# A change to a kernel

A Trainium2 kernel in raw Bass. Each change is traced through the code before it is run; then its result is given, and at the end why.

## The inputs

From the reference program:

~~~python
kernel_name = 'mk_conv_seq_d2_conv_nchw96_2a3662'
~~~

The reference program's inputs, by name, type and shape:

~~~text
x: float32 [32, 96, 56, 56]
L0_conv_conv_w: float32 [96, 1, 7, 7]
L0_conv_conv_b: float32 [96]
L0_conv_ln_g: float32 [96]
L0_conv_ln_b: float32 [96]
L0_conv_w1: float32 [96, 384]
L0_conv_b1: float32 [384]
L0_conv_w2: float32 [384, 96]
L0_conv_b2: float32 [96]
L0_conv_layer_scale: float32 [96, 1, 1]
L1_conv_gamma: float32 [96]
L1_conv_beta: float32 [96]
L1_conv_alpha: float32 []
L1_conv_ln1_g: float32 [96]
L1_conv_ln1_b: float32 [96]
L1_conv_in_proj_w: float32 [96, 384]
L1_conv_conv_w: float32 [192, 1, 3, 3]
L1_conv_conv_b: float32 [192]
L1_conv_x_proj_w: float32 [4, 38, 192]
L1_conv_dt_w: float32 [4, 192, 6]
L1_conv_dt_b: float32 [4, 192]
L1_conv_A_logs: float32 [768, 16]
L1_conv_Ds: float32 [768]
L1_conv_outnorm_g: float32 [192]
L1_conv_outnorm_b: float32 [192]
L1_conv_out_proj_w: float32 [192, 96]
~~~

## The kernel

This version passes the check below. Parts that the changes do not touch are left out, as marked.

~~~python
from contextlib import ExitStack
import concourse.bass as bass
from concourse import mybir
F32 = mybir.dt.float32
F32R = mybir.dt.float32r
ALU = mybir.AluOpType
ACT = mybir.ActivationFunctionType
C = 96
H = W = 56
PIX = H * W
ROWS = 8
RT = ROWS * W
NR = H // ROWS
STEPS = 2 * NR
# ... lines 15 to 22 left out
CS = 8
WPX = CS * CS
NWX = W // CS
WPI = (H // CS) * NWX
TW = 8
TOK = TW * WPX
DN = 2 * C
NS = 16
RK = 6
JB = 64
NJ = DN // JB
NQ = 2
MQ = NS // NQ
STEP = 1024
SPU = TW * JB * MQ // STEP
PHASE_J = [0, 0, 1, 2, 1, 2]
PHASE_H = [0, 1, 0, 0, 1, 1]
LAST_UNIT = [1, 4, 5]
UPP = len(PHASE_J)
SPP = UPP * SPU
UNITS = 2 * UPP
# ... lines 44 to 50 stand in the diff
SP_LEAST = 2.0 ** -80
NSLOT = 3
def rev(ap, n):
    return ap[:, n - 1::-1]
# ... lines 55 to 58 left out
def layer0(nc, x, conv_w, conv_b, ln_g, ln_b, w1, b1, w2, b2, layer_scale, gamma, beta, alpha, act_d, base_d):
    NB = x.shape[0]
    ctx = ExitStack()
    with ctx:
        def sb(name, shape, dt=F32):
            return ctx.enter_context(nc.sbuf_tensor(name, shape, dt))
# ... lines 65 to 128 left out
        chain = sem("chain")
# ... lines 130 to 134 left out
        with nc.Block() as block:
            @block.sync
            def _(sp):
# ... lines 138 to 155 left out
            def _(pool):
# ... lines 157 to 197 left out
            def _(pe):
# ... lines 199 to 267 left out
            def _(act):
# ... lines 269 to 322 left out
            def _(dve):
# ... lines 324 to 332 left out
                nc.vector.tensor_tensor(cw[:], eye4[:].unsqueeze(1).broadcast_to([128, 3 * PCOLS, 32]),
                                        cw_t[:].rearrange("p a d -> p (a d)").unsqueeze(2).broadcast_to(
                                            [128, 3 * PCOLS, 32]), ALU.mult).then_inc(w_built, 1)
                nc.vector.tensor_scalar(w1g[:], w1_s[:], vec[:, 1:2], None, ALU.mult).then_inc(w_built, 1)
                nc.vector.tensor_tensor(lsb[:], vec[:, 3:4], vec[:, 4:5], ALU.mult).then_inc(w_built, 1)
# ... lines 338 to 345 left out
                def conv_below(i, s, some):
# ... lines 347 to 351 left out
                    for q in some:
# ... lines 353 to 360 left out
                        if q < 2:
                            if rows < ROWS:
                                nc.vector.memset(whole[:, rows:ROWS, :], 0.0)
                            nc.vector.tensor_scalar(dst, src, weight, None, ALU.mult).then_inc(tap_done, 1)
                        else:
                            dve.wait_ge(tap_done, (i * STEPS + s) * len(dtaps) + q - 1)
                            nc.vector.scalar_tensor_tensor(dst, src, weight, dst, ALU.mult, ALU.add).then_inc(tap_done, 1)
# ... lines 368 to 380 left out
                def normalise(n):
                    dve.wait_ge(rstd_done, n + 1)
                    nc.vector.tensor_tensor(xn[:], cen_p[:, 0:RT], rstd[:], ALU.mult).then_inc(xn_done, 1)
                def add_image(i, par, r):
# ... lines 385 to 395 left out
                    if r == NR - 1:
                        b = i * 2 + par
                        last.then_inc(chain, 1)
                        dve.wait_ge(chain, b * 2 + 1)
                        nc.vector.tensor_copy(scale[:, par, 0:1], vec[:, 5:6])
                        nc.vector.bn_aggr(mv[:], stats[:]).then_inc(mv_done, 1)
                def finish(i, par):
                    b = i * 2 + par
                    dve.wait_ge(istd_done, b + 1)
                    nc.vector.tensor_tensor(scale[:, par, 0:1], scale[:, par, 0:1], istd[:, 1:2],
                                            ALU.mult).then_inc(chain, 1)
                    dve.wait_ge(chain, b * 2 + 2)
# ... lines 408 to 411 left out
                    nc.vector.scalar_tensor_tensor(mixed[:, par, :], acted[:, par, :], vec[:, 7:8], mixed[:, par, :],
                                                   ALU.mult, ALU.add).then_inc(based, 1)
                every = range(len(dtaps))
                def body(i, first=False, last=False):
                    for s in range(STEPS):
                        more = s + 2 < STEPS or not last
                        ahead = (i, s + 2) if s + 2 < STEPS else (i + 1, s + 2 - STEPS)
                        if more:
                            conv_below(*ahead, every[:CUT])
                        if not (last and s == STEPS - 1):
                            normalise(i * STEPS + s + 1)
                        if more:
                            conv_below(*ahead, every[CUT:])
                        if not first and s % NR == 0:
                            dve.wait_ge(stored[s // NR], i * 32)
                        add_image(i, s // NR, s % NR)
                        if more:
                            add_below(*ahead)
                        if s == 0 and not first:
# ... lines 431 to 438 left out
                body(0, first=True)
                if NB // 2 > 2:
                    with dve.Fori(1, NB // 2 - 1, 1) as i:
                        body(i)
                body(NB // 2 - 1, last=True)
                finish(NB // 2 - 1, 1)
ROW_ONE, ROW_B, ROW_C = RK, 16, 32
# ... lines 446 to 462 stand in the diff
         24: (1, 1, 1), 26: (1, 1, 2), 28: (1, 1, 3),
         36: (2, 0, 0), 38: (2, 0, 1), 41: (2, 0, 2), 42: (2, 0, 3), 45: (2, 1, 0)}
S_YE = {14: (0, 0, 0), 26: (0, 0, 1), 30: (0, 0, 2), 38: (0, 1, 0), 2: (-1, 1, 1), 6: (-1, 1, 2)}
LAG = 6
def layer1(nc, ln_g, ln_b, in_w, conv_w, conv_b, xproj_w, dt_w, dt_b, A_logs, Ds, on_g, on_b, out_w, alpha,
           act_d, base_d, cd, out, NT):
    ctx = ExitStack()
    with ctx:
        def sb(name, shape, dt=F32):
            return ctx.enter_context(nc.sbuf_tensor(name, shape, dt))
# ... lines 473 to 479 left out
        dt_l = sb("dt_l", [128, 2, NJ, 128])
        xp_l = sb("xp_l", [128, 2, NJ, 128])
# ... lines 482 to 487 left out
        cw_t = sb("cw_t1", [C, 2 * NJ, 3])
        cw = sb("cw1", [C, 2 * NJ * 3, 32])
# ... lines 490 to 492 left out
        dsk = sb("dsk", [JB, 4, NJ])
        dsum = sb("dsum", [JB, NJ])
        skip_l = sb("skip_l", [JB, NJ, JB])
        og = sb("og", [128, 2])
        ob = sb("ob", [128, 2])
        lng = sb("lng", [C, 2])
        alp = sb("alp", [C, 1])
        one_row = sb("one_row", [128, 1])
        eps1 = sb("eps1", [128, 1])
        ones = sb("ones", [128, 1])
        resets = sb("resets", [128, TW])
        ones_up = sb("ones_up", [128, 1])
        a_neg = sb("a_neg", [128, 4 * NJ, MQ])
        xa = sb("xa", [C, TOK])
        res = xa
        xc = sb("xc", [C, TOK])
        sq = sb("sq1", [128, TOK])
        xi = sb("xi", [128, 2, TOK])
        xs = sb("xs", [C, 2 * NJ, TOK])
        u = sb("u", [128, NJ, TOK])
# ... lines 513 to 517 left out
        dd = sb("dd", [128, 2, TOK])
        dl = sb("dl", [128, NJ, 2, TOK])
        du_t = sb("du_t", [128, NJ, TOK])
        dg = sb("dg", [128, 2, SPU, STEP])
        cc = sb("cc", [128, 2, SPU, STEP])
        state = sb("state", [128, NSLOT, TW, MQ * WPX])
        ye0 = sb("ye0", [128, NJ, TOK])
        yf = sb("yf", [128, 2, TOK])
# ... lines 526 to 534 left out
        pp_ready, pp_read = sem("pp_ready"), sem("pp_read")
        (act_in, ln_done, rs_done, shifts, u_done, z_done) = [
            sem(n + "_1") for n in "act_in ln_done rs_done shifts u_done z_done".split()]
        (sp_exp, sp_ln, sp_act, sp_prod, sp_min, dl_done, hd_done, reset_done) = [
            sem(n + "_1") for n in "sp_exp sp_ln sp_act sp_prod sp_min dl_done hd_done reset_done".split()]
        dl_in = [sem(f"dl_in{j}") for j in range(NJ)]
        cd_in = [sem(f"cd_in{f}") for f in range(2)]
        cc_in = [[sem(f"cc_in{h}{s}") for s in range(SPU)] for h in range(2)]
        (bt_ready, dg_done, dbu_ready, da_done, scan_done, hc_done, ysum_done, ye_done) = [
            sem(n + "_1") for n in "bt_ready dg_done dbu_ready da_done scan_done hc_done ysum_done ye_done".split()]
# ... lines 545 to 551 left out
        STORES = TW * 16
        def later(t):
            return not (isinstance(t, int) and t == 0)
        def has(t):
            return 0 <= t < NT if isinstance(t, int) else True
        def uses_before(b, name):
            at = [n for n, _ in PP].index(name)
            ahead = sum(off == 1 for _, off in PP)
            if isinstance(b, int) and b <= 0:
                if b < 0:
                    return sum(off == 1 for _, off in PP[:at])
                return ahead + sum(off >= 0 for _, off in PP[:at])
            start = ahead + sum(off >= 0 for _, off in PP)
            if isinstance(b, int) and b == NT - 1:
                return start + (b - 1) * len(PP) + sum(off <= 0 for _, off in PP[:at])
            if isinstance(b, int) and b == NT:
                whole = start + (NT - 2) * len(PP) + sum(off <= 0 for _, off in PP)
                return whole + sum(off < 0 for _, off in PP[:at])
# ... lines 570 to 575 stand in the diff
        def steps_before(T, f, of_phase):
# ... lines 577 to 584 stand in the diff
            @block.sync
            def _(sp):
                loads = []
                def load(dst, src):
                    loads.append(sp.dma_start(dst, src).then_inc(wl, 16))
# ... lines 590 to 594 left out
                with nc.allow_non_contiguous_dma(reason="small weights, once"):
                    for q in range(NQ):
                        load(a_neg[JB * q:JB * q + JB, :, :],
                             A_logs.rearrange("(g c) n -> c g n", c=JB)[:, :, MQ * q:MQ * q + MQ])
# ... lines 599 to 601 left out
                    load(dsk[:], Ds.rearrange("(k j c) -> c k j", c=JB, j=NJ))
                    for part, (rows, first) in enumerate(PARTS):
                        its = slice(first, first + rows)
# ... lines 605 to 625 left out
                def load_base(b):
                    T = b - 1
                    if has(b + 1):
                        sp.wait_ge(pp_ready, uses_before(b, "cen") + 1)
# ... lines 630 to 633 left out
                def store(b):
# ... lines 635 to 646 left out
                    sp.wait_ge(pp_read, uses_before(b, "yout") + 1)
# ... lines 648 to 650 left out
                def shift_rows(b):
                    sp.wait_ge(pp_read, uses_before(b, "xin1") + 1)
# ... lines 653 to 659 left out
                def both_halves(T, f, j):
                    sp.wait_ge(reset_done, chain(T, f, j) + 1)
                    for h in range(2):
                        for q in range(NQ):
                            sp.dma_start(dl[JB * q:JB * q + JB, j, h, :],
                                         dd[JB * h:JB * h + JB, 0, :]).then_inc(dl_in[j], 16)
                def c_out(b, f):
                    sp.wait_ge(pp_read, uses_before(b, f"xd{f}") + 1)
                    for h in range(2):
                        for q in range(NQ):
                            top = JB * h + ROW_C + MQ * q
                            sp.dma_start(cd[f, h, q].rearrange("s v m t -> m (s v) t"),
                                         xd[top:top + MQ, f, :].rearrange("m (w t) -> m w t", t=WPX)
                                         ).then_inc(cd_in[f], 16)
                def c_rows(T, f, h, s):
                    phase = T * 2 + f
                    if h == 0 and s == 0:
                        sp.wait_ge(cd_in[f], T * CDS + CDS)
                    if later(phase):
                        sp.wait_ge(hc_done, phase * SPP + (LAST_OF_H[h] * SPU + s + 1 - SPP))
                    for q in range(NQ):
                        sp.dma_start(cc[JB * q:JB * q + JB, h, s, :],
                                     cd[f, h, q, s].rearrange("v m t -> (v m t)").partition_broadcast(JB)
# ... lines 683 to 709 stand in the diff
                        else:
# ... lines 711 to 724 stand in the diff
                with sp.Fori(1, NT - 2, 1) as b:
                    body(b)
                body(NT - 2)
                body(NT - 1)
# ... lines 729 to 731 left out
            def _(pool):
                def fill_diag(dst, base, pattern, fill=1.0):
                    return nc.gpsimd.affine_select(out=dst, in_=dst, compare_op=ALU.not_equal, fill=fill, base=base,
                                                   pattern=pattern, channel_multiplier=1)
# ... lines 736 to 742 stand in the diff
                pool.wait_ge(consts, n)
                fill_diag(center[:], 0, [[-1, C]], fill=1.0 - 1.0 / C).then_inc(consts, 1)
                fill_diag(ident[:], 0, [[-1, 128]]).then_inc(consts, 1)
                n += 2
# ... lines 747 to 758 left out
                assert n == N_CONSTS
                def times_c(b, p):
                    f, _, h, slot, s = unit(p)
                    pool.wait_ge(scan_done, b * STEPS1 + p + 1)
                    if p % SPP < 2 * SPU:
                        pool.wait_ge(cc_in[h][s], (b * 2 + f + 1) * CCS)
                    its = state[:, slot, 2 * s:2 * s + 2, :].rearrange("p v x -> p (v x)")
                    nc.gpsimd.tensor_tensor(its, its, cc[:, h, s, :], ALU.mult).then_inc(hc_done, 1)
                def product(T, f, j):
                    pool.wait_ge(sp_act, chain(T, f, j) + 1)
                    nc.gpsimd.tensor_tensor(sp_y[:], sp_y[:], sp_w[:], ALU.mult).then_inc(sp_prod, 1)
                def step_size(T, f, j):
                    c = chain(T, f, j)
                    pool.wait_ge(sp_min, c + 1)
                    if j > 0:
                        pool.wait_ge(dl_in[j - 1], (T * 2 + f + 1) * DUPS)
                    elif later(T * 2 + f):
                        pool.wait_ge(dl_in[NJ - 1], (T * 2 + f) * DUPS)
                    nc.gpsimd.tensor_tensor(dd[:, 0, :], sp_r[:], sp_y[:], ALU.add).then_inc(dl_done, 1)
# ... lines 778 to 793 stand in the diff
                    nc.gpsimd.tensor_tensor(yf[:], yf[:], z[:], ALU.mult).then_inc(g_done, 1)
                def body(b):
# ... lines 796 to 810 stand in the diff
                body(0)
                with pool.Fori(1, NT - 1, 1) as b:
                    body(b)
# ... lines 814 to 816 left out
            def _(pe):
                pe.wait_ge(wl, N_WLOADS * 16)
                pe.wait_ge(consts, N_CONSTS)
# ... lines 820 to 822 left out
                for part, (rows, first) in enumerate(PARTS):
                    last = nc.tensor.matmul(pp[0:rows, 2 + part:3 + part], in_l[:, DN + first:DN + first + rows],
# ... lines 825 to 827 left out
                def inputs(T, p):
                    f, j, h, _, s = unit(p)
                    phase = T * 2 + f
                    if not (isinstance(T, int) and T == 0 and p < 2):
                        pe.wait_ge(scan_done, T * STEPS1 + p - 1)
# ... lines 833 to 839 stand in the diff
                        for q in range(NQ):
                            nc.tensor.matmul(dbu[p % 2][JB * q:JB * q + JB, TOK * v:TOK * v + TOK],
                                             du_t[its, j, 128 * s + JB * h:128 * s + JB * h + JB],
                                             dg[its, h, s, TOK * q:TOK * q + TOK],
                                             start=True, stop=True).then_inc(dbu_ready, 1)
                def sum_states(T, p):
                    f, j, h, slot, s = unit(p)
                    bank = yb[(j + f) % 2]
                    if s == 0:
                        pe.wait_ge(hc_done, T * STEPS1 + p + SPU)
                    if s == 0 and h == 0 and (later(T) or 3 * f + j > 1):
                        pe.wait_ge(ye_done, T * (2 * NJ) + 3 * f + j - 1)
                    for m in (2 * s, 2 * s + 1):
                        src = state[:, slot, :, m * WPX:m * WPX + WPX]
                        last = nc.tensor.matmul(bank[JB * (m % 2):JB * (m % 2) + JB, :].rearrange("p (w t) -> p w t", t=WPX),
                                                mask[:], src[:, ::-1, ::-1] if h else src,
                                                start=h == 0 and m < 2, stop=h == 1 and m >= MQ - 2)
# ... lines 857 to 859 left out
                def b_columns(T, f):
                    phase = T * 2 + f
                    pe.wait_ge(pp_read, uses_before(T - 1, f"xd{f}") + 1)
                    if later(phase):
                        pe.wait_ge(dg_done, phase * (2 * SPU))
# ... lines 865 to 868 left out
                def free_bank(b, name):
                    before = uses_before(b, name)
                    if not (isinstance(before, int) and before == 0):
                        pe.wait_ge(pp_read, before)
                def center_x(b):
# ... lines 874 to 876 left out
                    nc.tensor.matmul(pp[0:C, :], center[:], xa[:], start=True, stop=True).then_inc(pp_ready, 1)
                def var_x(b):
                    free_bank(b, "var")
                    nc.tensor.matmul(pp[0:C, :], mean[:], sq[0:C, :], start=True, stop=True).then_inc(pp_ready, 1)
                def x_in(b, m):
                    free_bank(b, f"xin{m}")
                    nc.tensor.matmul(pp[0:C, :], in_g[:, C * m:C * m + C], xc[:], start=True,
                                     stop=True).then_inc(pp_ready, 1)
                def conv(b, part):
# ... lines 886 to 888 left out
                    for d in (1, 0, 2):
                        a, c = max(0, 1 - d), CS - max(0, d - 1)
                        for q in range(4 - 2 * part):
                            cb = 4 * part + q
                            last = nc.tensor.matmul(windows(pp[32 * q:32 * q + 32, :])[:, :, :, a:c], cw[:, 3 * cb + d, :],
                                                    windows(xs[:, 2 * (cb % 3) + cb // 3, :])[:, :, :, a + d - 1:c + d - 1],
                                                    start=d == 1, stop=d == 2)
                    last.then_inc(pp_ready, 1)
                def x_dbl(b, f):
                    free_bank(b, f"xd{f}")
                    pe.wait_ge(u_done, b + 2)
                    for j in range(NJ):
                        last = nc.tensor.matmul(pp[:], xp_l[0:JB, f, j, :], u[0:JB, j, :], start=j == 0, stop=j == NJ - 1)
                    last.then_inc(pp_ready, 1)
                def gate_in(b, part):
                    rows, channel = PARTS[part]
                    free_bank(b, f"z{part}")
                    nc.tensor.matmul(pp[0:rows, :], in_g[:, DN + channel:DN + channel + rows], xc[:],
                                     start=True, stop=True).then_inc(pp_ready, 1)
# ... lines 908 to 915 stand in the diff
                        last = nc.tensor.transpose(pp[:, 128 * s:128 * s + 128], dd[:, 1, 128 * s:128 * s + 128], ident[:])
                    last.then_inc(pp_ready, 1)
                def y_whole(b, part):
                    T = b - 1
                    free_bank(b, f"yf{part}")
                    pe.wait_ge(ye_done, T * (2 * NJ) + 5 + part)
# ... lines 922 to 925 left out
                    last.then_inc(pp_ready, 1)
                def y_mean(b):
                    free_bank(b, "ymean")
                    for part, (rows, _) in enumerate(PARTS):
                        last = nc.tensor.matmul(pp[:], mean_y[0:rows, :], yf[0:rows, part, :], start=part == 0, stop=part == 1)
                    last.then_inc(pp_ready, 1)
                def y_var(b):
                    free_bank(b, "yvar")
                    pe.wait_ge(ysq_done, b)
                    for part, (rows, _) in enumerate(PARTS):
                        last = nc.tensor.matmul(pp[:], mean_y[0:rows, :], ye0[0:rows, 1 + part, :], start=part == 0,
                                                stop=part == 1)
                    last.then_inc(pp_ready, 1)
                def y_out(b):
                    free_bank(b, "yout")
                    pe.wait_ge(g_done, b)
                    for part, (rows, _) in enumerate(PARTS):
                        last = nc.tensor.matmul(pp[0:C, :], out_l[0:rows, part, :], yf[0:rows, part, :], start=part == 0,
                                                stop=part == 1)
                    last.then_inc(pp_ready, 1)
                def front(b, p):
                    if has(b + 1):
                        if p == S_CEN:
                            center_x(b)
                        if p == S_VAR:
                            var_x(b)
                        if p in S_XIN:
                            x_in(b, S_XIN.index(p))
                        if p in S_CONV:
                            conv(b, S_CONV.index(p))
                        if p in S_XD:
                            x_dbl(b, S_XD.index(p))
                        if p in S_Z:
                            gate_in(b, S_Z.index(p))
                    if has(b - 1):
                        if p in S_YF:
                            y_whole(b, S_YF.index(p))
                        if p == S_YMEAN:
                            y_mean(b)
                        if p == S_YVAR:
# ... lines 966 to 978 stand in the diff
                            b_columns(b + 1 - f, f)
                def body(b):
                    for p in range(STEPS1):
                        if p < STEPS1 - 1 and has(b):
                            inputs(b, p + 1)
                        if p == STEPS1 - 1 and has(b + 1):
# ... lines 985 to 987 left out
                        if p < LAG and has(b - 1):
                            sum_states(b - 1, p - LAG + STEPS1)
# ... lines 990 to 997 left out
            def _(act):
                act.wait_ge(wl, N_WLOADS * 16)
                act.wait_ge(consts, N_CONSTS)
# ... lines 1001 to 1010 left out
                def decays(T, p):
# ... lines 1012 to 1015 left out
                    if later(T) or U >= NSLOT:
                        act.wait_ge(ysum_done, (T * UNITS + U - NSLOT) * SPU + s + 1)
                    k = f + 2 * h
                    for m in (2 * s, 2 * s + 1):
                        nc.scalar.activation(state[:, slot, :, m * WPX:m * WPX + WPX],
                                             dl[:, j, h, :].rearrange("p (w t) -> p w t", t=WPX), ACT.Exp,
                                             scale=a_neg[:, k * NJ + j, m:m + 1]).then_inc(da_done, 1)
                def squares(b):
                    act.wait_ge(pp_ready, uses_before(b, "cen") + 1)
                    nc.scalar.activation(xc[:], pp[0:C, :], ACT.Copy)
                    nc.scalar.activation(sq[0:C, :], pp[0:C, :], ACT.Square).then_inc(pp_read, 1)
                def x_scale(b):
                    act.wait_ge(pp_ready, uses_before(b, "var") + 1)
                    nc.scalar.activation(sq[0:C, :], pp[0:C, :], ACT.Ln, bias=eps1[0:C, 0:1]).then_inc(ln_done, 1)
                    act.wait_ge(ln_done, b + 2)
                    nc.scalar.activation(pp[0:C, :], sq[0:C, :], ACT.Exp, scale=-0.5).then_inc(rs_done, 1)
                def x_in(b, m):
                    act.wait_ge(pp_ready, uses_before(b, f"xin{m}") + 1)
                    nc.scalar.activation(xi[0:C, m, :], pp[0:C, :], ACT.Identity, bias=xbias[:, m:m + 1]).then_inc(pp_read, 1)
                def conv_out(b, part):
                    act.wait_ge(pp_ready, uses_before(b, f"cv{part}") + 1)
                    js = (0, 1) if part == 0 else (2,)
                    if has(b) and later(b + 1):
                        act.wait_ge(hd_done, chain(b, 1, js[-1]) + 1)
                        act.wait_ge(ysum_done, (b * UNITS + PHASE_J.index(js[-1])) * SPU + 1)
# ... lines 1041 to 1045 left out
                    last.then_inc(pp_read, 1)
                def conv_silu(b):
                    act.wait_ge(pp_read, uses_before(b, "cv1") + 1)
                    nc.scalar.activation(u[:], u[:], ACT.Silu).then_inc(u_done, 1)
                def gate_silu(b):
                    act.wait_ge(pp_read, uses_before(b - 1, "z1") + 1)
# ... lines 1052 to 1054 left out
                def xd_out(b, f):
                    act.wait_ge(pp_ready, uses_before(b, f"xd{f}") + 1)
# ... lines 1057 to 1064 left out
                    last.then_inc(pp_read, 1)
                def gate_in(b, part):
                    rows, _ = PARTS[part]
                    act.wait_ge(pp_ready, uses_before(b, f"z{part}") + 1)
                    nc.scalar.activation(zi[0:rows, part, :], pp[0:rows, :], ACT.Identity,
                                         bias=zbias[0:rows, part:part + 1]).then_inc(pp_read, 1)
                def softplus(b, f, j):
                    c = chain(b + 1 - f, f, j)
                    use = uses_before(b, f"s{f}{j}")
                    act.wait_ge(pp_ready, use + 1)
                    if later(c):
                        act.wait_ge(dl_done, c)
                    nc.scalar.activation(sp_a[:], pp[:], ACT.Abs)
                    nc.scalar.activation(sp_r[:], pp[:], ACT.Relu).then_inc(pp_read, 1)
                    act.wait_ge(pp_read, use + 1)
                    nc.scalar.activation(sp_y[:], sp_a[:], ACT.Exp, scale=-1.0).then_inc(sp_exp, 1)
                def logarithms(T, f, j):
                    c = chain(T, f, j)
                    act.wait_ge(sp_exp, c + 1)
                    nc.scalar.activation(sp_w[:], sp_y[:], ACT.Ln, scale=SP_B, bias=ones[:, 0:1]).then_inc(sp_ln, 1)
# ... lines 1085 to 1092 stand in the diff
                    nc.scalar.activation(du_t[:, j, :], pp[:], ACT.Copy).then_inc(pp_read, 1)
                def y_bank(T, f, j):
                    act.wait_ge(ysum_done, (T * UNITS + UPP * f + LAST_UNIT[j] + 1) * SPU)
                    if f == 1 and j == 0 and has(T + 1):
                        act.wait_ge(shifts, (T + 2) * SHIFTS)
# ... lines 1098 to 1103 stand in the diff
                    rows, _ = PARTS[part]
                    act.wait_ge(pp_ready, uses_before(b, f"yf{part}") + 1)
                    nc.scalar.activation(yf[0:rows, part, :], pp[0:rows, :], ACT.Copy).then_inc(pp_read, 1)
                def y_squares(b):
                    act.wait_ge(pp_read, uses_before(b, "ymean") + 1)
                    nc.scalar.activation(ye0[:, 1:3, :], yf[:], ACT.Square).then_inc(ysq_done, 1)
                def y_scale(b):
                    act.wait_ge(pp_ready, uses_before(b, "yvar") + 1)
# ... lines 1112 to 1114 left out
                def y_affine(b, part):
                    rows, _ = PARTS[part]
                    act.wait_ge(pp_read, uses_before(b, "yvar") + 1)
                    nc.scalar.activation(yf[0:rows, part, :], yf[0:rows, part, :], ACT.Identity,
                                         scale=og[0:rows, part:part + 1], bias=ob[0:rows, part:part + 1]).then_inc(yaff_done, 1)
                def body(b):
                    for p in range(STEPS1):
                        if p < STEPS1 - SPU and has(b):
# ... lines 1123 to 1138 stand in the diff
                                y_bank(b + back, f, j)
                        if has(b - 1):
                            if p in S_YF:
                                y_whole(b, S_YF.index(p))
# ... lines 1143 to 1148 left out
                        if has(b + 1):
                            if p == S_CEN:
                                squares(b)
                            if p == S_VAR:
                                x_scale(b)
                            if p in S_XIN:
                                x_in(b, S_XIN.index(p))
                            if p in S_CONV:
                                conv_out(b, S_CONV.index(p))
                            if p in S_XD:
                                xd_out(b, S_XD.index(p))
                            if p in S_Z:
                                gate_in(b, S_Z.index(p))
                        if p == S_SILU:
# ... lines 1163 to 1174 left out
            def _(dve):
                dve.wait_ge(wl, N_WLOADS * 16)
                dve.wait_ge(consts, N_CONSTS)
                nc.vector.tensor_scalar(in_g[:], in_l, lng[:, 0:1], None, ALU.mult)
                nc.vector.tensor_tensor(cw[:], eye3[:].unsqueeze(1).broadcast_to([C, 6 * NJ, 32]),
                                        cw_t[:].rearrange("p b x -> p (b x)").unsqueeze(2).broadcast_to([C, 6 * NJ, 32]),
                                        ALU.mult)
                nc.vector.tensor_reduce(dsum[:], dsk[:].rearrange("p k j -> p j k"), mybir.AxisListType.X, ALU.add).then_inc(wfold, 1)
                dve.wait_ge(wfold, 1)
                nc.vector.tensor_tensor(skip_l[:], mask[0:JB, :].unsqueeze(1).broadcast_to([JB, NJ, JB]),
                                        dsum[:].unsqueeze(2).broadcast_to([JB, NJ, JB]), ALU.mult).then_inc(wfold, 1)
                dve.wait_ge(a_exp_done, 1)
                nc.vector.tensor_scalar(a_neg[:], a_neg[:], A_LEAST, -1.0, ALU.max, ALU.mult).then_inc(a_built, 1)
                def diagonals(T, f, h, s):
                    phase = T * 2 + f
                    dve.wait_ge(bt_ready, phase + 1)
                    if later(phase):
                        dve.wait_ge(dbu_ready, phase * (SPP * 4) + (LAST_OF_H[h] * SPU + s + 1 - SPP) * 4)
                    nc.vector.tensor_tensor(dg[:, h, s, :].rearrange("p (n t) -> p n t", t=JB),
                                            b_t[:, 2 * NS * s + NS * h:2 * NS * s + NS * h + NS].unsqueeze(2).broadcast_to(
                                                [128, NS, JB]),
                                            mask[:].unsqueeze(1).broadcast_to([128, NS, JB]), ALU.mult).then_inc(dg_done, 1)
                def scan(b, p):
                    _, _, _, slot, s = unit(p)
                    if s == 0:
                        dve.wait_ge(da_done, (b * UNITS + p // SPU + 1) * MQ)
                    dve.wait_ge(dbu_ready, (b * STEPS1 + p + 1) * 4)
                    its = state[:, slot, 2 * s:2 * s + 2, :].rearrange("p v x -> p (v x)")
                    nc.vector.tensor_tensor_scan(its, its, dbu[p % 2][:], 0.0, ALU.mult, ALU.add).then_inc(scan_done, 1)
                def lesser(T, f, j):
# ... lines 1205 to 1216 stand in the diff
                def take_mean(b):
                    dve.wait_ge(pp_ready, uses_before(b, "ymean") + 1)
                    for part, (rows, _) in enumerate(PARTS):
                        last = nc.vector.tensor_tensor(yf[0:rows, part, :], yf[0:rows, part, :], pp[0:rows, :], ALU.subtract)
                    last.then_inc(pp_read, 1)
                def scale_y(b):
                    dve.wait_ge(yrs_done, b)
                    for part, (rows, _) in enumerate(PARTS):
                        last = nc.vector.tensor_tensor(yf[0:rows, part, :], yf[0:rows, part, :], pp[0:rows, :], ALU.mult)
                    last.then_inc(pp_read, 1)
                def output(b):
                    dve.wait_ge(pp_ready, uses_before(b, "yout") + 1)
                    dve.wait_ge(base_in, b * 16)
                    nc.vector.scalar_tensor_tensor(res[:], pp[0:C, :], alp[:, 0:1], res[:], ALU.mult,
                                                   ALU.add).then_inc(pp_read, 1)
                def body(b):
                    for p in range(STEPS1):
                        if p in BUILD:
                            ahead, h, s = BUILD[p]
                            if has(b + ahead // 2):
                                diagonals(b + ahead // 2, ahead % 2, h, s)
                        if has(b + 1) and p == S_NORM:
                            normalise(b)
                        if has(b - 1):
                            if p == S_TAKEN:
                                take_mean(b)
                            if p == S_SCALED:
# ... lines 1244 to 1257 stand in the diff
                    body(b)
                body(NT - 1)
                body(NT)
_L0 = ["conv_w", "conv_b", "ln_g", "ln_b", "w1", "b1", "w2", "b2", "layer_scale"]
_L1 = ["ln1_g", "ln1_b", "in_proj_w", "conv_w", "conv_b", "x_proj_w", "dt_w", "dt_b", "A_logs", "Ds", "outnorm_g",
       "outnorm_b", "out_proj_w"]
def program(nc, ap, out):
# ... lines 1265 to 1270 left out
    cd = nc.dram_tensor("cd", (2, 2, NQ, SPU, 2, MQ, WPX), F32, kind="Internal").ap()
# ... lines 1272 to 1287 left out
~~~

## The check

Each version is built for the chip and then run in the instruction-level simulator with its race detector on. The run must end, and the outputs must be finite and agree with the reference within bounds. A version can fail by a data race, a semaphore race, a deadlock, NaN or inf, wrong values, a read of memory that it has not written, or a refusal by the build. The simulator fills memory that was never written with NaN and refuses most reads of bytes that still belong to an earlier tile. The race detector takes semaphore waits and drains, with what follows from them, as order. Queue order serves between TensorE's matmuls and transposes, except in the row-tile case below; on another engine it does not order a compute instruction's write after an earlier compute instruction's read, whatever the distance. It also counts as data races, when nothing orders them, two engines on one PSUM bank and 32-partition quadrant, reads included; two matmuls from different row tiles of one tiling mode into one bank and quadrant; and two Pool instructions in which different Q7 cores both read or both write the same 16 partitions, the cores being counted from each operand's start partition. A wait on an engine's compute instruction covers its earlier compute instructions. Most reads of SBUF or PSUM bytes last written under another tensor's name are refused, padding included.

## Change 1, to the kernel above

~~~diff
--- before.py
+++ after.py
@@ -44,7 +44,7 @@
 STEPS1 = 2 * SPP
 LAST_OF_H = [3, 5]
 LNEPS = 1e-5
-RESET = 2.0 ** 90
+ROOT_RESET = 2.0 ** 45
 A_LEAST = 1e-20
 SP_B, SP_P = 5 / 6, 0.6
 SP_SHIFT = 2.0 ** -21
@@ -446,17 +446,17 @@
 N_WLOADS = 4 + 2 + 3 + 1 + 4 * 2 + 2 * 2 * NJ * 5
 N_CONSTS = 28
 PARTS = [(2 * JB, 0), (JB, 2 * JB)]
-PP = [("cen", 1), ("var", 1), ("s10", 0), ("yf0", -1), ("yf1", -1), ("ymean", -1), ("s11", 0), ("d10", 0),
-      ("xin0", 1), ("xin1", 1), ("yvar", -1), ("s12", 0), ("cv0", 1), ("d11", 0), ("yout", -1), ("d12", 0),
-      ("cv1", 1), ("xd0", 1), ("xd1", 1), ("s00", 1), ("z0", 1), ("z1", 1), ("s01", 1), ("d00", 1),
-      ("s02", 1), ("d01", 1), ("d02", 1)]
-S_CEN, S_VAR, S_NORM = 1, 2, 3
+PP = [("cen", 1), ("yf0", -1), ("s10", 0), ("var", 1), ("d02", 0), ("yf1", -1), ("ymean", -1), ("s11", 0), ("d10", 0),
+      ("xin0", 1), ("xin1", 1), ("yvar", -1), ("s12", 0), ("d11", 0), ("cv0", 1), ("d12", 0), ("cv1", 1),
+      ("xd0", 1), ("xd1", 1), ("s00", 1), ("z0", 1), ("z1", 1), ("yout", -1), ("s01", 1), ("d00", 1),
+      ("s02", 1), ("d01", 1)]
+S_CEN, S_VAR, S_NORM = 1, 5, 7
 S_YF, S_YMEAN, S_TAKEN, S_YSQ, S_YVAR, S_SCALED, S_AFFINE, S_GATED, S_YOUT, S_OUT = (
-    [6, 7], 9, 10, 11, 14, 15, [16, 17], 18, 21, 22)
-S_XIN, S_CONV, S_SILU, S_XD, S_Z = [12, 13], [17, 24], 25, [27, 29], [33, 34]
-CHAIN = {5: (1, 0), 10: (1, 1), 16: (1, 2), 31: (0, 0), 36: (0, 1), 41: (0, 2)}
-DUT = {11: (1, 0), 19: (1, 1), 23: (1, 2), 37: (0, 0), 43: (0, 1), 47: (0, 2)}
-L_LOG, L_PROD, L_MIN, L_SUM, L_U, L_RESET = 1, 2, 3, 4, 5, 6
+    [3, 8], 9, 11, 12, 15, 17, [19, 20], 21, 34, 36)
+S_XIN, S_CONV, S_SILU, S_XD, S_Z = [13, 14], [21, 26], 27, [28, 29], [32, 33]
+CHAINS = [(4, 1, 0), (11, 1, 1), (18, 1, 2), (31, 0, 0), (38, 0, 1), (45, 0, 2)]
+DUT = {12: (0, 1, 0), 20: (0, 1, 1), 25: (0, 1, 2), 40: (1, 0, 0), 47: (1, 0, 1), 7: (0, 0, 2)}
+L_LOG, L_PROD, L_MIN, L_U = 1, 2, 5, 5
 S_BT = {8: 1, 32: 0}
 BUILD = {0: (0, 1, 1), 2: (0, 1, 2), 4: (0, 1, 3),
          12: (1, 0, 0), 14: (1, 0, 1), 17: (1, 0, 2), 18: (1, 0, 3), 21: (1, 1, 0),
@@ -570,6 +570,9 @@
             return b * len(PP) + (start - len(PP) + at)
         def tile_of(b, name):
             return b + dict(PP)[name]
+        def turned_by(T, f, j):
+            name = f"d{f}{j}"
+            return uses_before(T - dict(PP)[name], name)
         def unit(p):
             f, of_phase = p // SPP, p % SPP // SPU
             return f, PHASE_J[of_phase], PHASE_H[of_phase], p // SPU % NSLOT, p % SPU
@@ -577,8 +580,13 @@
             return T * STEPS1 + f * SPP + of_phase * SPU
         def chain(T, f, j):
             return T * (2 * NJ) + f * NJ + j
-        def chains_at(p, lag):
-            return [CHAIN[p - lag]] if p - lag in CHAIN else []
+        def chains_at(b, p, lag):
+            due = []
+            for first, f, j in CHAINS:
+                T = b + 1 - f - (first + lag) // STEPS1
+                if (first + lag) % STEPS1 == p and has(T):
+                    due.append((T, f, j))
+            return due
         def in_order(ap, f):
             return ap if f == 0 else turned(ap)
         with nc.Block() as block:
@@ -683,27 +691,34 @@
                                      ).then_inc(cc_in[h][s], 16)
                 def body(b):
                     if has(b):
-                        for s in range(1, SPU):
-                            c_rows(b, 0, 1, s)
+                        c_rows(b, 0, 1, 1)
                     if has(b - 1):
                         load_base(b)
                     if has(b):
+                        c_rows(b, 0, 1, 2)
+                        c_rows(b, 0, 1, 3)
+                        both_halves(b, 0, 2)
                         both_halves(b, 1, 0)
+                        c_rows(b, 1, 0, 0)
                     if has(b + 1):
                         shift_rows(b)
                     if has(b):
-                        c_rows(b, 1, 0, 0)
-                        c_rows(b, 1, 0, 1)
+                        for s in range(1, SPU):
+                            c_rows(b, 1, 0, s)
                         both_halves(b, 1, 1)
-                        c_rows(b, 1, 0, 2)
-                        c_rows(b, 1, 0, 3)
+                        c_rows(b, 1, 1, 0)
+                        c_rows(b, 1, 1, 1)
                         both_halves(b, 1, 2)
-                        c_rows(b, 1, 1, 0)
+                        c_rows(b, 1, 1, 2)
+                        c_rows(b, 1, 1, 3)
+                    if has(b + 1):
+                        c_out(b, 0)
                     if has(b - 1):
                         store(b)
-                    if has(b):
-                        for s in range(1, SPU):
-                            c_rows(b, 1, 1, s)
+                    if has(b + 1):
+                        both_halves(b + 1, 0, 0)
+                        c_rows(b + 1, 0, 0, 0)
+                        c_rows(b + 1, 0, 0, 1)
                     if has(b + 2):
                         if has(b - 1):
                             sp.wait_ge(stored, b * STORES)
@@ -711,14 +726,11 @@
                             sp.wait_ge(pp_ready, uses_before(b, "cen") + 1)
                         load_act(b + 2)
                     if has(b + 1):
-                        c_out(b, 0)
-                        both_halves(b + 1, 0, 0)
-                        for s in range(SPU):
-                            c_rows(b + 1, 0, 0, s)
+                        c_rows(b + 1, 0, 0, 2)
+                        c_rows(b + 1, 0, 0, 3)
                         c_out(b, 1)
                         both_halves(b + 1, 0, 1)
                         c_rows(b + 1, 0, 1, 0)
-                        both_halves(b + 1, 0, 2)
                 load_act(0)
                 body(-1)
                 body(0)
@@ -736,7 +748,7 @@
                 n = 0
                 for buf, v in ((dt_l, 0.0), (xp_l, 0.0), (center, -1.0 / C), (mean, 1.0 / C), (mean_y, 1.0 / DN),
                                (eye3, 0.0), (ident, 0.0), (mask, 0.0), (pick_b, 0.0), (one_row, 0.0), (eps1, LNEPS),
-                               (ones, 1.0), (resets, RESET), (ones_up, 1.0 + SP_SHIFT), (xs, 0.0), (yf, 0.0),
+                               (ones, 1.0), (resets, ROOT_RESET), (ones_up, 1.0 + SP_SHIFT), (xs, 0.0), (yf, 0.0),
                                (zi, 0.0)):
                     nc.gpsimd.memset(buf[:], v).then_inc(consts, 1)
                     n += 1
@@ -778,16 +790,23 @@
                 def times_u(T, f, j):
                     c = chain(T, f, j)
                     pool.wait_ge(dl_done, c + 1)
-                    made = T if f == 1 else T - 1
                     if j > 0:
-                        pool.wait_ge(pp_ready, uses_before(made, f"d{f}{j - 1}") + 1)
-                    elif later(T * 2 + f):
-                        pool.wait_ge(pp_ready, uses_before(T - 1, f"d{1 - f}{NJ - 1}") + 1)
+                        pool.wait_ge(pp_ready, turned_by(T, f, j - 1) + 1)
+                    elif f == 1:
+                        pool.wait_ge(pp_ready, turned_by(T, 0, NJ - 1) + 1)
+                    elif later(T):
+                        pool.wait_ge(pp_ready, turned_by(T - 1, 1, NJ - 1) + 1)
                     if f == 0:
                         nc.gpsimd.tensor_tensor(dd[:, 1, :], dd[:, 0, :], u[:, j, :], ALU.mult).then_inc(hd_done, 1)
                     else:
                         nc.gpsimd.tensor_tensor(windows(dd[:, 1, :]), windows(dd[:, 0, :]), turned(u[:, j, :]),
                                                 ALU.mult).then_inc(hd_done, 1)
+                def reset(T, f, j):
+                    phase = T * 2 + f
+                    pool.wait_ge(hd_done, chain(T, f, j) + 1)
+                    if later(phase):
+                        pool.wait_ge(da_done, phase * (UPP * MQ) + (LAST_UNIT[j] + 1 - UPP) * MQ)
+                    nc.gpsimd.tensor_tensor(dd[:, 0, 0::WPX], resets[:], resets[:], ALU.mult).then_inc(reset_done, 1)
                 def gate(T):
                     pool.wait_ge(yaff_done, T * 2 + 2)
                     pool.wait_ge(z_done, T + 1)
@@ -796,15 +815,12 @@
                     for p in range(STEPS1):
                         if has(b):
                             times_c(b, p)
-                        for f, j in chains_at(p, L_PROD):
-                            if has(b + 1 - f):
-                                product(b + 1 - f, f, j)
-                        for f, j in chains_at(p, L_SUM):
-                            if has(b + 1 - f):
-                                step_size(b + 1 - f, f, j)
-                        for f, j in chains_at(p, L_U):
-                            if has(b + 1 - f):
-                                times_u(b + 1 - f, f, j)
+                        for T, f, j in chains_at(b, p, L_PROD):
+                            product(T, f, j)
+                        for T, f, j in chains_at(b, p, L_U):
+                            step_size(T, f, j)
+                            times_u(T, f, j)
+                            reset(T, f, j)
                         if p == S_GATED and has(b - 1):
                             gate(b - 1)
                 body(-1)
@@ -833,7 +849,7 @@
                     if p % SPP < 2 * SPU:
                         pe.wait_ge(dg_done, phase * (2 * SPU) + h * SPU + s + 1)
                     if s == 0 and h == 0:
-                        pe.wait_ge(pp_read, uses_before(T if f == 1 else T - 1, f"d{f}{j}") + 1)
+                        pe.wait_ge(pp_read, turned_by(T, f, j) + 1)
                     pe.sem_inc(inputs_due, 1)
                     for v in range(2):
                         its = slice(JB * v, JB * v + JB)
@@ -908,8 +924,7 @@
                 def steps_of(b, f, j):
                     free_bank(b, f"s{f}{j}")
                     nc.tensor.matmul(pp[:], dt_l[:, f, j, :], xd[:, f, :], start=True, stop=True).then_inc(pp_ready, 1)
-                def inputs_turned(b, f, j):
-                    T = b + 1 - f
+                def inputs_turned(b, T, f, j):
                     free_bank(b, f"d{f}{j}")
                     pe.wait_ge(hd_done, chain(T, f, j) + 1)
                     for s in range(SPU):
@@ -966,13 +981,12 @@
                             y_var(b)
                         if p == S_YOUT:
                             y_out(b)
-                    for f, j in chains_at(p, 0):
-                        if has(b + 1 - f):
-                            steps_of(b, f, j)
+                    for _, f, j in chains_at(b, p, 0):
+                        steps_of(b, f, j)
                     if p in DUT:
-                        f, j = DUT[p]
-                        if has(b + 1 - f):
-                            inputs_turned(b, f, j)
+                        ahead, f, j = DUT[p]
+                        if has(b + ahead):
+                            inputs_turned(b, b + ahead, f, j)
                     if p in S_BT:
                         f = S_BT[p]
                         if has(b + 1 - f):
@@ -1085,8 +1099,8 @@
                     nc.scalar.activation(sp_a[:], sp_y[:], ACT.Ln, bias=ones_up[:, 0:1])
                     act.wait_ge(sp_ln, c + 1)
                     nc.scalar.activation(sp_w[:], sp_w[:], ACT.Exp, scale=-SP_P).then_inc(sp_act, 1)
-                def inputs_turned(b, f, j):
-                    phase = (b + 1 - f) * 2 + f
+                def inputs_turned(b, T, f, j):
+                    phase = T * 2 + f
                     act.wait_ge(pp_ready, uses_before(b, f"d{f}{j}") + 1)
                     if later(phase):
                         act.wait_ge(dbu_ready, phase * (SPP * 4) + (LAST_UNIT[j] + 1 - UPP) * (SPU * 4))
@@ -1098,6 +1112,8 @@
                     if f == 0:
                         nc.scalar.activation(ye0[:, j, :], yb[j % 2][:], ACT.Copy).then_inc(ye_done, 1)
                     else:
+                        if j == 2 and has(T + 2):
+                            act.wait_ge(rs_done, T + 3)
                         dst = xi[:, j, :] if j < 2 else sq[:]
                         nc.scalar.activation(windows(dst), turned(yb[(j + 1) % 2][:]), ACT.Copy).then_inc(ye_done, 1)
                 def y_whole(b, part):
@@ -1123,16 +1139,14 @@
                             decays(b, p + SPU)
                         if p >= STEPS1 - SPU and has(b + 1):
                             decays(b + 1, p + SPU - STEPS1)
-                        for f, j in chains_at(p, 0):
-                            if has(b + 1 - f):
-                                softplus(b, f, j)
-                        for f, j in chains_at(p, L_LOG):
-                            if has(b + 1 - f):
-                                logarithms(b + 1 - f, f, j)
+                        for _, f, j in chains_at(b, p, 0):
+                            softplus(b, f, j)
+                        for T, f, j in chains_at(b, p, L_LOG):
+                            logarithms(T, f, j)
                         if p in DUT:
-                            f, j = DUT[p]
-                            if has(b + 1 - f):
-                                inputs_turned(b, f, j)
+                            ahead, f, j = DUT[p]
+                            if has(b + ahead):
+                                inputs_turned(b, b + ahead, f, j)
                         if p in S_YE:
                             back, f, j = S_YE[p]
                             if has(b + back):
@@ -1205,12 +1219,6 @@
                     dve.wait_ge(sp_prod, chain(T, f, j) + 1)
                     nc.vector.scalar_tensor_tensor(sp_y[:], sp_y[:], SP_LEAST, sp_a[:], ALU.max,
                                                    ALU.min).then_inc(sp_min, 1)
-                def reset(T, f, j):
-                    dve.wait_ge(hd_done, chain(T, f, j) + 1)
-                    phase = T * 2 + f
-                    if later(phase):
-                        dve.wait_ge(da_done, phase * (UPP * MQ) + (LAST_UNIT[j] + 1 - UPP) * MQ)
-                    nc.vector.tensor_copy(dd[:, 0, 0::WPX], resets[:]).then_inc(reset_done, 1)
                 def normalise(b):
                     dve.wait_ge(rs_done, b + 2)
                     nc.vector.tensor_tensor(xc[:], xc[:], pp[0:C, :], ALU.mult).then_inc(pp_read, 1)
@@ -1244,14 +1252,10 @@
                                 scale_y(b)
                             if p == S_OUT:
                                 output(b)
-                        for f, j in chains_at(p, L_MIN):
-                            if has(b + 1 - f):
-                                lesser(b + 1 - f, f, j)
+                        for T, f, j in chains_at(b, p, L_MIN):
+                            lesser(T, f, j)
                         if has(b):
                             scan(b, p)
-                        for f, j in chains_at(p, L_RESET):
-                            if has(b + 1 - f):
-                                reset(b + 1 - f, f, j)
                 body(-1)
                 body(0)
                 with dve.Fori(1, NT - 1, 1) as b:
~~~

### Trace

Step 1. The hunks in order.
- `RESET` becomes `ROOT_RESET = 2**45`.
- `PP`, the `S_*` steps, `CHAINS`, `DUT` and the lags are re-timed. `d02` gets offset 0. The lags become L_LOG 1, L_PROD 2, L_MIN 5, L_U 5.
- `turned_by` is added, and `chains_at` takes b and wraps past STEPS1.
- The SP body is reordered (c_rows, both_halves, c_out, store, load_act).
- The memset value of `resets` changes.
- Pool `times_u` gets new waits. `reset` moves from DVE to Pool and writes `dd[:, 0, 0::WPX]`. The Pool body is rewritten.
- PE `inputs` waits through `turned_by`, and `inputs_turned` and `front` take T from the table.
- ACT `inputs_turned` takes T, and `y_bank` gains a wait on `rs_done`. The ACT body follows.
- DVE loses `reset`, and its body follows.

Step 2. Constants and PP order. SPU = 8·64·8/1024 = 4, SPP = 24, STEPS1 = 48. The steps issuing on `pp` are: cen 1, yf0 3, s10 4, var 5, d02 7, yf1 8, ymean 9, s11 11, d10 12, xin 13 and 14, yvar 15, s12 18, d11 20, cv0 21, d12 25, cv1 26, xd 28 and 29, s00 31, z 32 and 33, yout 34, s01 38, d00 40, s02 45, d01 47. This is exactly the new `PP` order, with no two on one step, so the pp_ready and pp_read counts agree with issue.

Step 3. The wrapped chain. For (45, 0, 2), lag 2 gives p = 47 with T = b+1. Lag 5 gives 50, hence p = 2 of the next body with T = b+1-0-1 = b. In body(-1) product runs at 47 for T = 0, and body(0) runs lesser, step_size, times_u and reset at p = 2 for T = 0. In body(NT-1), T = NT-1 still satisfies `has`; in body(NT), T = NT is refused. Chain numbers stay in order: (b,0,2) ends at p = 2 and (b,1,0) starts at p = 4, where softplus waits `dl_done` ≥ c. Consistent.

Step 4. `turned_by`. For d02 and d1j it is uses_before(T), for d00 and d01 uses_before(T-1). Inside a loop with T = b = 1, T-1 is a register 0, and the formula gives ahead + at - 5, while the integer branch counts only the negative offsets before the name. All five (yf0, yf1, ymean, yvar, yout) stand before d00 and d01, so the two agree.

Step 5. Does the same shortfall hurt other b-1 calls, now that yout stands after xd1 and z1? `b_columns` with f = 1 and T = b = 1 uses uses_before(T - 1, "xd1"): the formula is short by one. PE reaches it at p = 8 of body 1, long after `free_bank` for s00 in body 0 waited for the xd1 read, so the stronger order is already held. `gate_silu` uses uses_before(b - 1, "z1"), also short by one. The z1 read and the zi write are ACT's own at p = 33 of body 0. ACT's softplus for s01 at p = 38 executed `act.wait_ge(pp_read, use + 1)`, which covers them. Neither weak wait loses an order.

Step 6. Do DVE and Pool lock? DVE at p runs lesser before scan(p); Pool runs times_c(p), which needs scan(p), before its chain work. With L_MIN = 5 and L_PROD = 2, lesser at step 9 needs the product of Pool step 6. Pool step_size at 9 needs that lesser, issued before scan(9). The equality L_MIN = L_U is harmless, because lesser comes before scan and step_size after times_c. No cycle.

Step 7. The moved reset. `wait_ge(hd_done, chain + 1)` orders it after times_u's read of `dd[:, 0, :]`, and with it after step_size's write. Its shape is 512/64 = 8 columns, matching `resets` [128, 8]. 2^45·2^45 = 2^90 is exact in fp32. All operands are SBUF at partition 0, and the Trainium skill says each Q7 core serves its own 16 partitions, so no cross-core access arises. `resets` is filled by Pool and ordered by `pool.wait_ge(consts, n)`.

Its `da_done` wait protects dl from `both_halves`. (1,1) at Pool 16 needs unit 4's decays, at ACT 12 to 15. (1,2) at 23 needs unit 5, ACT 16 to 19. (0,1) at 43 needs unit 10, ACT 36 to 39. (0,2) at 2 needs unit 11, ACT 40 to 43 of the body before. All lie earlier, so no cycle.

Step 8. The halves of dd. step_size (1,0) at p = 9 waits dl_in[2] for (b,0,2), which SP issues before `both_halves(b, 1, 0)`. `dd[:, 1, :]` is released by turned_by: (1,0) at 9 waits for d02 at PE 7; (0,0) at 36 waits for d12 at 25; (0,2) at 2 waits for d01 at 47. du_t for (0,2) at ACT 7 is used by inputs(12), issued at PE 11 behind `turned_by + 1`. dl for unit 3 is needed at ACT 8, after Pool 2.

Step 9. SP order. c_rows(b,0,1,1..3) need times_c 45 to 47 of the previous body; load_base needs cen at 1; halves (0,2) Pool 2; (1,0) Pool 9; c_rows(b,1,0,0) needs times_c 12; shift_rows needs xin1 at 14; (1,1) 16; c_rows(b,1,1) needs 20 to 23; (1,2) 23; c_out 28; store 36; halves (0,0) 36; c_rows(b+1,0,0) needs 36 to 39; c_out(b,1) 29; (0,1) 43; c_rows(b+1,0,1,0) needs 44. Each consumer comes later: Pool 43 needs dl_in[0], ACT 44 needs decays of the next tile, and times_c 24 needs the copies issued after step 12.

Does c_out(b,0) overwrite `cd[0]` while c_rows(b,0,..) still reads it? SP has by then waited for hc_done through step 23, and times_c 0 to 7 waited cc_in. Ordered. `cd[1]` is covered the same way by the waits on steps 36 to 39.

Step 10. The sq buffer. squares writes it at ACT 1, var reads it at PE 5, x_scale's Ln rewrites it and its Exp reads it. y_bank(b-1,1,2) writes all of sq at ACT 6. On ACT, queue order does not order a write after an earlier read, so an order is needed: `act.wait_ge(rs_done, T + 3)` with T = b-1 is b+2, exactly x_scale(b)'s count from body(-1). Where has(b+1) fails there is no x_scale. yf1 reads sq at PE 8 behind ye_done (T·6+6), and yf0 runs at PE 3 behind the fifth, at ACT 2, whose ysum is at PE 1.

Step 11. The pp bank with DVE readers. var is held until normalise at DVE 7, before scan 7; PE's d02 at 7 follows inputs(8), which needs only scan 6. ymean → take_mean 11 → s11 at 11 follows the same pattern. yvar → scale_y 17 → s12 at 18. yout 34 → output 36 → s01 38. y_squares at 12 needs take_mean, and yvar at 15 needs y_squares. ye0[:, 1] is next written at ACT 26. No cycle.

Step 12. u and z. conv_out cv0 at ACT 21 waits hd_done of (b,1,1), Pool 16; cv1 at 26 waits (b,1,2), Pool 23. The late times_u (b,0,2) at p = 2 still reads tile b and is covered by that count. gate at Pool 21 precedes S_SILU 27; the call and wait of gate_silu lie in left-out lines that the diff does not touch.

Step 13. The removed DVE reset took waits on hd_done and da_done with it. lesser waits sp_prod, scan waits da_done itself, and normalise waits rs_done, so none of the printed DVE operations borrowed them.

Step 14. No fault was found. The riskiest new access is Pool's write to `dd[:, 0, 0::WPX]` after times_u's read, closed by `pool.wait_ge(hd_done, chain(T, f, j) + 1)`; next comes the sq write, closed by the rs_done wait. The remaining doubt is in left-out lines. The forecast is a pass.

Verdict before the run: it passes the check (chance of passing: 83 in 100).

### Result

The version passed the check. It also gave the right result on a Trainium2 chip.

## Why change 1 passed

A near version failed with a data race:

~~~text
RaceCondition: Single-core race (core 0)
WRITE(sq1) without proper synchronization with prior op READ(sq1) which is Activation instruction #1901, but this WRITE is only synchronized with Activation instructions through #1900.
Prior Instruction I-8730 : ACT Activation wait:S[ln_done_1]>=R[Activation_tmp_8727] out=[dt.float32@pp_set:[[512, 96], [1, 512]]] in=[dt.float32@sq1_set:[[512, 96], [1, 512]], 0, -0.5, 0] func=ActivationFunctionType.Exp  update:S[rs_done_1]++1
[cut]
~~~

From that version to this one:

~~~diff
--- before.py
+++ after.py
@@ -45,5 +45,5 @@
 LAST_OF_H = [3, 5]
 LNEPS = 1e-5
-RESET = 2.0 ** 90
+ROOT_RESET = 2.0 ** 45
 A_LEAST = 1e-20
 SP_B, SP_P = 5 / 6, 0.6
@@ -445,5 +445,5 @@
 ROW_ONE, ROW_B, ROW_C = RK, 16, 32
 N_WLOADS = 4 + 2 + 3 + 1 + 4 * 2 + 2 * 2 * NJ * 5
-N_CONSTS = 27
+N_CONSTS = 28
 PARTS = [(2 * JB, 0), (JB, 2 * JB)]
 PP = [("cen", 1), ("yf0", -1), ("s10", 0), ("var", 1), ("d02", 0), ("yf1", -1), ("ymean", -1), ("s11", 0), ("d10", 0),
@@ -501,4 +501,5 @@
         eps1 = sb("eps1", [128, 1])
         ones = sb("ones", [128, 1])
+        resets = sb("resets", [128, TW])
         ones_up = sb("ones_up", [128, 1])
         a_neg = sb("a_neg", [128, 4 * NJ, MQ])
@@ -748,5 +749,5 @@
                 for buf, v in ((dt_l, 0.0), (xp_l, 0.0), (center, -1.0 / C), (mean, 1.0 / C), (mean_y, 1.0 / DN),
                                (eye3, 0.0), (ident, 0.0), (mask, 0.0), (pick_b, 0.0), (one_row, 0.0), (eps1, LNEPS),
-                               (ones, 1.0), (ones_up, 1.0 + SP_SHIFT), (xs, 0.0), (yf, 0.0),
+                               (ones, 1.0), (resets, ROOT_RESET), (ones_up, 1.0 + SP_SHIFT), (xs, 0.0), (yf, 0.0),
                                (zi, 0.0)):
                     nc.gpsimd.memset(buf[:], v).then_inc(consts, 1)
@@ -806,5 +807,5 @@
                     if later(phase):
                         pool.wait_ge(da_done, phase * (UPP * MQ) + (LAST_UNIT[j] + 1 - UPP) * MQ)
-                    nc.gpsimd.memset(dd[:, 0, 0::WPX], RESET).then_inc(reset_done, 1)
+                    nc.gpsimd.tensor_tensor(dd[:, 0, 0::WPX], resets[:], resets[:], ALU.mult).then_inc(reset_done, 1)
                 def gate(T):
                     pool.wait_ge(yaff_done, T * 2 + 2)
@@ -1112,4 +1113,6 @@
                         nc.scalar.activation(ye0[:, j, :], yb[j % 2][:], ACT.Copy).then_inc(ye_done, 1)
                     else:
+                        if j == 2 and has(T + 2):
+                            act.wait_ge(rs_done, T + 3)
                         dst = xi[:, j, :] if j < 2 else sq[:]
                         nc.scalar.activation(windows(dst), turned(yb[(j + 1) % 2][:]), ACT.Copy).then_inc(ye_done, 1)
~~~

The weakest place is `sq`. `x_scale` at ACT step 5 runs an `ACT.Exp` that reads `sq[0:C, :]`. `y_bank(b - 1, 1, 2)` at ACT step 6 then overwrites `sq`. By the check's stated rule, ACT's queue order does not order that write after the read.

In the kernel before the change, `S_VAR` and `S_NORM` were 2 and 3. `normalise` waits for `rs_done` and precedes scan 3 on DVE. At PE step 5, `inputs` for step 6 waits for `scan_done` of `T * STEPS1 + 5`, so scans 0 to 4. The last `sum_states` step of that unit follows at PE 5, and `y_bank` waits for its `ysum_done`. With `S_NORM` at 7, that chain no longer reaches the `Exp`.

The near version shows the gap. I-8730 is the `Exp` reading `sq1_set`, with `rs_done_1` as its update. A write to `sq1` is ordered only through #1900, likely the `Ln` that `ln_done` covers. The message as printed does not name the writer; the only added line that concerns `sq` is the wait before `y_bank`'s write, and with it the version passed.

This version adds `act.wait_ge(rs_done, T + 3)`. With T = b - 1 that is b + 2, which is `x_scale(b)`'s count starting from `body(-1)`. The guard `has(T + 2)` equals `has(b + 1)`, so in `y_bank(b - 1, 1, 2)` the wait exists exactly where `x_scale(b)` does.

The trace in hindsight. The forecast was right. Step 10 decided it: it named the `Exp` read, the `y_bank` write and the count b+2, which is the pair the near version's message points to. Step 14 put Pool's reset first and `sq` second; the near version failed at `sq`. The simulator pass settles the left-out-lines doubt of step 14 for the check, and the chip run gave the right result. Step 12 on `gate_silu` (whose wait on `pp_read` is printed, unlike its call) and the yf reads in step 10 rested partly on left-out lines. Steps 4 and 5 recount correctly: `ahead + at - 5` against `ahead + at - 4` for xd1 and z1, with later reads already awaited.

To carry over. When a re-timing moves a wait on one engine later, check each same-engine write after read that was ordered only through that wait by way of other engines. Match any new semaphore count and guard to the exact reading instruction.
